# A change to a kernel

A Trainium2 kernel in raw Bass. Each change is traced through the code before it is run; then its result is given, and at the end why.

## The inputs

The reference program's inputs, by name, type and shape:

~~~text
x: float32 [12500, 64]
src: int32 [400000]
dst: int32 [400000]
edge_attr_64: float32 [400000, 64]
edge_type_8: int32 [400000]
node_type_4: int32 [12500]
L0_gnn_W1: float32 [128, 64]
L0_gnn_b1: float32 [64]
L0_gnn_W2: float32 [64, 64]
L0_gnn_b2: float32 [64]
L1_gnn_u: float32 [128, 64]
L1_gnn_W1: float32 [192, 64]
L1_gnn_b1: float32 [64]
L1_gnn_W2: float32 [64, 64]
L1_gnn_b2: float32 [64]
L2_gnn_W_gc: float32 [64, 3]
L2_gnn_b_gc: float32 [1, 3]
L2_gnn_W_lin: float32 [64, 64]
L2_gnn_b_lin: float32 [64]
L3_gnn_Wk: float32 [4, 64, 64]
L3_gnn_Wq: float32 [4, 64, 64]
L3_gnn_Wv: float32 [4, 64, 64]
L3_gnn_Wa: float32 [4, 64, 64]
L3_gnn_rel_att: float32 [4, 8, 16, 16]
L3_gnn_rel_msg: float32 [4, 8, 16, 16]
L3_gnn_rel_pri: float32 [4, 8]
~~~

## The kernel

This version passes the check below. Parts that the changes do not touch are left out, as marked.

~~~python
from contextlib import ExitStack
import concourse.bass as bass
from concourse import mybir
P = 128
SUB = 5
KS = 5
COLS = SUB * KS
F = 64
NB = 7
H, HD, ET, NTY = 4, 16, 8, 4
HR = HD + 1
ROW3 = H * (HR + 1)
# ... lines 13 to 18 stand in the diff
F32 = mybir.dt.float32
BF16 = mybir.dt.bfloat16
I32 = mybir.dt.int32
# ... lines 22 to 24 left out
AX = mybir.AxisListType.X
def spread(ap, n):
    return ap.unsqueeze(len(ap.shape)).broadcast_to([*ap.shape, n])
def spread_mid(ap, n):
    return ap.unsqueeze(1).broadcast_to([ap.shape[0], n, ap.shape[1]])
def rows(table, index):
    return bass.IndirectOffsetOnAxis(ap=index, axis=0)
class Link:
    def __init__(self, eng, sem, base):
        self.eng, self.sem, self.base, self.n = eng, sem, base, 0
# ... lines 35 to 38 left out
def gnn_program(nc, x, src, dst, attr, etype, ntype, w, out):
    N, E = x.shape[0], src.shape[0]
    J = E // P
    CL = J // SUB
    T = J // COLS
    NG = T * KS
    NC = P * SUB
    NT = -(-N // P)
    NP = NT * P
    NBAT = NT // NB
    LAST = N - (NT - 1) * P
    assert E == P * SUB * CL and T * KS == CL and T % 2 == 1 and NT % NB == 0 and NBAT % 2 == 0 and NBAT >= 4
    NPAIR = T * PER
# ... lines 52 to 55 left out
    perm_d = scratch("perm", (E, KEY))
    tab_a = scratch("tab_a", (NP, F))
    tab_b = scratch("tab_b", (NP, F))
# ... lines 59 to 62 left out
    car2 = scratch("car2", (NC + 1, F))
    tab_q = scratch("tab_q", (NP, F))
    tab_t = scratch("tab_t", (NP * ET, 2 * F))
    run3 = scratch("run3", (E, ROW3))
    car3 = scratch("car3", (NC + 1, ROW3))
    def chains(d):
# ... lines 69 to 75 stand in the diff
            return ctx.enter_context(nc.semaphore(name))
        pair = [ctx.enter_context(nc.psum_tensor(f"pair{i}", [P, 1024], F32)) for i in range(2)]
        bank = [ctx.enter_context(nc.psum_tensor(f"bank{i}", [P, 512], F32)) for i in range(4)]
        x_sb = sb("x_sb", [P, NT + NB, F])
        side = sb("side", [P, NT, F])
        src_i = sb("src_i", [P, SUB, CL + KS], I32)
        t_idx = sb("t_idx", [P, SUB, CL + KS], I32)
        cont = sb("cont", [P, SUB, CL + KS])
# ... lines 84 to 86 left out
        ones = sb("ones", [P, P])
# ... lines 88 to 90 left out
        iota_bf = sb("iota_bf", [P, P], BF16)
# ... lines 92 to 102 left out
        fj = sb("fj", [P, NC])
        fjp = sb("fjp", [P, NC])
        nt_i = sb("nt_i", [P, NT], I32)
        nmask = sb("nmask", [P, NTY, NT + 1])
        w_ab = sb("w_ab", [F, 2, F])
        b1_0 = sb("b1_0", [P, F])
# ... lines 109 to 111 left out
        w1u_1 = sb("w1u_1", [F, F])
        u_col = sb("u_col", [F, 1])
        b1_1 = sb("b1_1", [F, 1])
        c_1 = sb("c_1", [F, 1])
# ... lines 116 to 120 left out
        w_kvq = sb("w_kvq", [P, NTY // 2, 3 * F])
        w_a3 = sb("w_a3", [F, NTY, F])
        w_rel = sb("w_rel", [P, ET, 2 * F])
        pri = sb("pri", [F, H, ET])
        cnt = sb("cnt", [P, NT])
# ... lines 126 to 132 stand in the diff
        zeros = sb("zeros", [P, COLS * F], F32, A)
        at = [sb(f"at{i}", [P, SUB, KS, KEY], F32, A) for i in range(2)]
        st_sh = [sb(f"st_sh{i}", [P, SUB, KS], BF16, A) for i in range(2)]
# ... lines 136 to 160 stand in the diff
        prod = [sb(f"prod{i}", [P, SUB, NT], F32, A) for i in range(2)]
        past = sb("past", [NT, NPAIR], F32, A)
        nwork = sb("nwork", [P, 8, NT], F32, A)
        nwork_i = sb("nwork_i", [P, NT], I32, A)
        A.close()
        gi = [sb(f"gi{i}", [P, SUB, KS], I32) for i in range(2)]
# ... lines 167 to 169 left out
        zst = sb("zst", [P, SUB, ROW3])
# ... lines 171 to 207 left out
        xm = [sb(f"xm{i}", [P, NTY, F]) for i in range(2)]
        xmT = [sb(f"xmT{i}", [P, NTY // 2, P]) for i in range(2)]
        kvT = [sb(f"kvT{i}", [P, P]) for i in range(2)]
        trow = [sb(f"trow{i}", [P, ET, 2 * F]) for i in range(2)]
# ... lines 212 to 217 stand in the diff
                                                 ("staged", "tr", "ev", "mm", "a", "b", "a_out")]
        l_out = [sem(f"l_b_out{i}") for i in range(2)]
# ... lines 220 to 226 stand in the diff
        p_oh, p_mm, p_ac, p_zero = [sem("p_" + n) for n in ("onehot", "sums", "added", "zeroed")]
        fr, fr_w, scat = sem("first_rows_in"), sem("first_rows_out"), sem("starts_scattered")
        b_t1, b_p1, b_a, b_s, b_u, b_tr, b_h, b_msg, b_st = [
            sem("b_" + n) for n in ("keep", "open", "side", "run", "sum", "tr", "relu", "msg", "staged")]
        c_t1, c_s, c_st = sem("c_keep"), sem("c_run"), sem("c_staged")
        d_t1, d_q, d_pr, d_ar, d_mp, d_m, d_dm, d_ex, d_wm, d_ta, d_acc, d_st = [
            sem("d_" + n) for n in ("keep", "side", "prod", "score", "open", "max", "diff", "exp", "wmsg",
                                    "decay", "acc", "staged")]
        g_in = [sem(f"gat_in{i}") for i in range(KS)]
        e_in = [sem(f"side_in{i}") for i in range(2)]
        r_out = [sem(f"run_out{i}") for i in range(2)]
        k_tl, k_tr, k_ev, k_fu, k_tb, k_row, k_out, k_sc = [
            sem("k_" + n) for n in ("tails", "tr", "ev", "full", "trback", "rows", "out", "scan")]
        n_st = {c: sem(f"n{c}_staged") for c in "123"}
# ... lines 241 to 247 left out
        ch_pre, ch_k = sem("ch_pre"), sem("ch_k")
# ... lines 249 to 252 left out
        ZR = 9
# ... lines 254 to 258 left out
        def gathered(eng, n, t, k):
            eng.wait_ge(g_in[k], (n * T + t) * (16 * SUB) + 16 * SUB)
        def scattered(eng, t, tp):
            eng.wait_ge(a_sc[tp], t * (8 * COLS) - (0 if tp == 0 else 8 * COLS))
        def all_scattered(eng):
            for tp in range(2):
# ... lines 265 to 270 stand in the diff
                body(t, 1, False)
                body(t + 1, 0, False)
# ... lines 273 to 279 stand in the diff
            (w1_1[:], w["L1_gnn_W1"][0:2 * F, :]), (w1u_1[:], w["L1_gnn_W1"][2 * F:3 * F, :]),
            (u_col[:], col(w["L1_gnn_u"][0])), (b1_1[:], col(w["L1_gnn_b1"])),
            (w2_1[:], w["L1_gnn_W2"]), (b2_1[:], wide(w["L1_gnn_b2"])),
            (w_2[:, 0:F], w["L2_W_lin_T"]), (w_2[:, F:F + 3], w["L2_gnn_W_gc"]),
            (bgc[:], wide(w["L2_gnn_b_gc"][0])), (blin[:], wide(w["L2_gnn_b_lin"])),
        ]
        for ty in range(NTY):
            for i, n in enumerate(("k", "v", "q")):
# ... lines 288 to 295 stand in the diff
                      .rearrange("p a h e -> p (a h) e")))
        W_IN = 16 * len(loads)
        block = ctx.enter_context(nc.Block())
        @block.sync
# ... lines 300 to 325 stand in the diff
                for s in range(SUB):
                    sp.dma_start(at[tp][:, s, :, 0:F], chains(attr)[:, s, bass.ds(t * (KS * F), KS * F)].rearrange(
# ... lines 328 to 334 stand in the diff
            def first_out(n):
                sp.wait_ge(fr, 16 * SUB * (n + 1))
                sp.dma_start(chains(starts_d)[:, :, 0:F], first_rows[:]).then_inc(fr_w, 16)
# ... lines 338 to 341 left out
            def load_block(j, i):
                at_block = sp.value_load(pair_i[0:1, 0, bass.ds(j, 1)], min_val=0, max_val=CL - 1)
                sp.dma_start(blk[i][:].unsqueeze(1), blocks_d[:, bass.ds(at_block, 1)]).then_inc(p_ld[i], 16)
            def edge_io(c, side_done, run_done, run_d, width, with_side):
                def load(t, tp):
                    sp.dma_start(edge0[tp][:].rearrange("p s k f -> p s (k f)"),
                                 chains(starts_d)[:, :, bass.ds(t * (KS * F), KS * F)]).then_inc(e_in[tp], 16)
# ... lines 349 to 351 left out
                def body(t, tp):
                    if c == "b":
                        for i in range(PER):
                            sp.wait_ge(p_mm, t * PER + (i - PER + 1))
                            load_block(t * PER + i, i)
                    if with_side:
                        sp.wait_ge(side_done, t * KS)
                        load(t + 1, 1 - tp)
                    sp.wait_ge(run_done, t * KS)
                    store(t - 1, 1 - tp)
# ... lines 362 to 371 left out
                if c == "b":
                    for i in range(PER):
                        sp.wait_ge(p_mm, (T - 1) * PER + (i - PER + 1))
                        load_block((T - 1) * PER + i, i)
                sp.wait_ge(run_done, (T - 1) * KS)
                store(T - 2, 1)
                sp.wait_ge(run_done, T * KS)
                store(T - 1, 0)
                for tp in range(2):
                    sp.wait_ge(r_out[tp], 16 + 16 * ("bcd".index(c) + 1) * tiles_of(tp))
            def carry_out(n, car, width):
                sp.wait_ge(k_row, n + 1)
                sp.dma_start(car[0:NC, :].rearrange("(c p) f -> p c f", p=P), full[:, :, 0:width]).then_inc(k_out, 16)
                sp.dma_start(car[NC:NC + 1, :], neutral[0:1, 0:width]).then_inc(k_out, 16)
# ... lines 386 to 391 stand in the diff
            def table_out(c, b, table):
                sp.wait_ge(n_use[c], b + 1)
                sp.dma_start(node_tiles(table)[:, bass.ds(b * NB, NB), :], x_sb[:, bass.ds(b * NB, NB), :]
                             ).then_inc(n_out[c], 16)
            with loop(sp, 0, NBAT) as b:
# ... lines 397 to 406 left out
            sp.dma_start(node_tiles(tab_q), side[:]).then_inc(n_out["2"], 16)
# ... lines 408 to 411 left out
            sp.wait_ge(n_use["3"], NBAT)
            sp.dma_start(node_tiles(out[0:N - LAST, :]), x_sb[:, 0:NT - 1, :]).then_inc(o_out, 16)
            sp.dma_start(out[N - LAST:N, :], x_sb[0:LAST, NT - 1, :]).then_inc(o_out, 16)
            sp.wait_ge(o_out, 32)
        @block.gpsimd
        def _(pool):
# ... lines 418 to 429 stand in the diff
                pool.nop(nofuse=True)
                for k in range(KS):
                    pool.wait_ge(a_idx, t * KS + (k + 1))
# ... lines 433 to 440 stand in the diff
                pool.wait_ge(a_done, 1)
                pool.wait_ge(e0_z, 16 * T)
                if n:
# ... lines 444 to 449 left out
                for t in range(NT):
                    pool.indirect_dma_start(starts_d, rows(starts_d, start_x[:, t:t + 1]), side[:, t, :], None,
                                            bounds_check=E - 1, oob_is_err=False).then_inc(scat, 16)
# ... lines 453 to 455 left out
            def gathers(c, table, width, staged, per, used):
                def body(t, tp, first):
                    pool.wait_ge(staged, (t + 1) * per)
                    pool.nop(nofuse=True)
                    for k in range(KS):
                        if not first:
                            pool.wait_ge(used, t * KS + (k - KS + 1))
                            pool.nop(nofuse=True)
                        for s in range(SUB):
                            pool.indirect_dma_start(gat[:, k, s, 0:width], None, table,
                                                    rows(table, gi[tp][:, s, k:k + 1])).then_inc(g_in[k], 16)
# ... lines 467 to 488 left out
            pool.wait_ge(n_out["1"], 16 * NBAT)
# ... lines 490 to 493 left out
                pool.wait_ge(t_o[i], 16 + 8 * NT)
            gathers("d", tab_t, 2 * F, d_st, 3, d_wm)
            node_rows("3", run3, car3, ROW3, 2)
# ... lines 497 to 520 stand in the diff
                act.activation(st_dh[tp][:], d_hi[:, :, cs], ACT.Copy).then_inc(a_st, 1)
                act.activation(st_dl[tp][:], d_lo[:, :, cs], ACT.Copy).then_inc(a_st, 1)
            def key_column(t, tp):
                act.activation(at[tp][:, :, :, AGW], src_i[:, :, bass.ds(t * KS, KS)], ACT.Copy).then_inc(a_col, 1)
# ... lines 525 to 530 stand in the diff
                if not first:
                    act.wait_ge(a_idx, t * KS)
                stage_a(t + 1, 1 - tp)
# ... lines 534 to 540 stand in the diff
                act.activation(ct[tp][:], cont[:, :, cs], ACT.Copy).then_inc(st, 1)
                if with_pen:
                    act.activation(pn[tp][:], cont[:, :, cs], ACT.Copy, bias=-FAR, scale=FAR).then_inc(st, 1)
            act.wait_ge(a_done, 1)
            stage("b", b_st, src_i, 0, 0, True)
# ... lines 546 to 640 left out
            def stage3(b):
# ... lines 642 to 644 left out
                act.activation(cT[0:F, 0:4, :], pair[0][0:F, 0:512].rearrange("p (c n) -> p c n", c=4),
                               ACT.Copy).then_inc(n_a2["3"], 1)
                act.activation(cT[0:F, 4:NB, :], pair[0][0:F, 512:NB * P].rearrange("p (c n) -> p c n", n=P),
                               ACT.Copy).then_inc(n_a2["3"], 1)
# ... lines 649 to 651 left out
        def _(pe):
            def transposes(dst_pair, source, m):
                pe.nop(nofuse=True)
                for i in range(NB):
# ... lines 656 to 673 stand in the diff
                for c in range(NB):
# ... lines 675 to 692 stand in the diff
            def phase_a(t, tp, first):
                for k in range(KS):
                    n, q = t * KS + k, (tp + k) % 2
                    pe.wait_ge(a_oh, n + 1)
                    pe.matmul(acc, up_bf[:], flat(oh_s[q][:]), start=False, stop=False, skip_group_check=True
                              ).then_inc(a_pos, 1)
                    pe.wait_ge(a_od, n * 2 + 2)
                    for s in range(SUB):
                        last = pe.matmul(hist, oh_lo[q][:, s, :], oh_hi[q][:, s, :], start=False, stop=False,
                                         skip_group_check=True)
                    last.then_inc(a_red, 1)
# ... lines 704 to 710 stand in the diff
            pe.matmul(bank[0][:, 0:NT], upper[:], deg[:], start=True, stop=True)
            pe.matmul(bank[1][:, 0:NT], ones[:], deg[:], start=True, stop=True).then_inc(a_hist, 1)
            pe.wait_ge(a_end, 1)
            pe.transpose(bank[2][0:NT, 0:P], ends[:, 3, :], ident[:]).then_inc(a_hist, 1)
            pe.wait_ge(a_end, 2)
            for o in range(0, NPAIR, 512):
                n = min(512, NPAIR - o)
                last = pe.matmul(pair[0][:, o:o + n], ones[0:NT, :], past[:, o:o + n], start=True, stop=True)
            last.then_inc(a_hist, 1)
# ... lines 720 to 743 left out
            def bucket_sums(j, i, early):
# ... lines 745 to 747 left out
                for s in range(SUB):
                    last = pe.matmul(pair[i % 2][:, 0:AGW], ohb[i % 2][:, s, :], blk[i][:, s, 0:AGW],
# ... lines 750 to 762 left out
            def carry(n, width, parts):
                pe.wait_ge(k_tl, n + 1)
                for j in range(parts):
                    for s in range(SUB):
                        last = pe.transpose(pair[j][0:width, s * P:(s + 1) * P], tails[:, s, j, 0:width], ident[:])
                last.then_inc(k_tr, 1)
                pe.wait_ge(k_fu, n + 1)
                for j in range(parts):
                    for c in range(SUB):
                        last = pe.transpose(bank[j][:, c * width:(c + 1) * width],
# ... lines 773 to 775 left out
            with loop(pe, 0, NBAT) as b:
# ... lines 777 to 784 left out
                for i in range(NB):
                    last = pe.matmul(bank[0][:, i * F:(i + 1) * F], hTn[:, i, :], w2_1[:], start=True, stop=True)
                last.then_inc(n_m["1"], 1)
            carry(1, F, 1)
            with loop(pe, 0, NBAT) as b:
# ... lines 790 to 792 left out
                for i in range(NB):
                    last = pe.matmul(bank[0][:, i * (F + 3):(i + 1) * (F + 3)], cT[0:F, i, :], w_2[:],
                                     start=True, stop=True)
                last.then_inc(n_m["2"], 1)
            def xm_T(n, i):
                pe.wait_ge(tv, n + 1)
                pe.nop(nofuse=True)
                for a in range(2):
                    last = pe.transpose(bank[i][:, a * P:(a + 1) * P],
                                        xm[i][:, 2 * a:2 * a + 2, :].rearrange("p a f -> p (a f)"), ident[:])
                last.then_inc(tp1, 1)
            def project(n, i):
# ... lines 805 to 807 left out
                for a in range(2):
                    last = pe.matmul(pair[0][:, 512:512 + F], xmT[i][:, a, :], w_kvq[:, a, 2 * F:3 * F],
# ... lines 810 to 813 left out
            with loop(pe, 0, NT - 1, 2) as n:
                for i in range(2):
# ... lines 816 to 818 left out
                    for g in range(2):
                        last = pe.matmul(pair[1][:, g * 512:(g + 1) * 512], kvT[i][:],
# ... lines 821 to 826 left out
            with loop(pe, 0, NBAT) as b:
# ... lines 828 to 830 left out
                for i in range(NB):
                    o = pair[1][:, i * 256:(i + 1) * 256] if i < 4 else pair[0][:, (i - 4) * 256:(i - 3) * 256]
                    last = pe.matmul(o, cT[0:F, i, :], w_a3[:].rearrange("p a f -> p (a f)"),
                                     start=True, stop=True)
                last.then_inc(n_m["3"], 1)
        @block.vector
        def _(v):
            TT = v.tensor_tensor
            TS = v.tensor_scalar
            tokens = iter(range(20))
            def token():
                i = next(tokens)
# ... lines 843 to 854 stand in the diff
                    token().then_inc(q, 16)
            token().then_inc(ta3, 2)
            token().then_inc(l_a, 1)
            v.memset(ones[:], 1.0).then_inc(cst_v, 1)
            for i in range(2):
                v.memset(at[i][:, :, :, F:F + 1], 1.0).then_inc(pre, 1)
            v.memset(zero_bf[:], 0.0).then_inc(pre, 1)
            v.memset(eps_c[:], LN_EPS).then_inc(pre, 1)
# ... lines 863 to 930 stand in the diff
            v.wait_ge(ch_pre, link.n)
            link(TT(base[:, 0, :], ends[:, 1, :], ends[:, 0, :], ALU.subtract))
# ... lines 933 to 941 stand in the diff
                n = t * KS + k
                if not (first and k < 2):
                    v.wait_ge(a_adv, n - 1)
                TT(oh_s[q][:], spread_mid(iota_bf[:, 0:NT], SUB), spread(st_sh[tp][:, :, k], NT), ALU.is_equal
# ... lines 946 to 952 left out
            def positions(t, tp, k, first):
# ... lines 954 to 958 left out
                TT(prod[q][:], bank[3][:, 0:SUB * NT].rearrange("p (s h) -> p s h", s=SUB), oh_s[q][:], ALU.mult
                   ).then_inc(a_prod, 1)
# ... lines 961 to 981 stand in the diff
            W = lambda i: nwork[:, i, :]
            link(v.tensor_copy(W(0), bank[1][:, 0:NT]))
            v.tensor_tensor_scan(W(1), ones[:, 0:NT], W(0), 0.0, ALU.mult, ALU.add).then_inc(ch_pre, 1)
            link.n += 1
            v.wait_ge(ch_pre, link.n)
            link(TT(W(1), W(1), W(0), ALU.subtract))
# ... lines 988 to 1009 left out
            TT(U(3), U(2), hcol[:, 0:NT], ALU.add).then_inc(a_end, 1)
            v.wait_ge(a_hist, 3)
            link(v.tensor_copy(endT[:], bank[2][0:NT, 0:1]))
            TS(past[:], jj[0:NT, :], endT[:, 0:1], None, ALU.is_gt).then_inc(a_end, 1)
            v.wait_ge(a_hist, 4)
            link(TS(lo_of[:], pair[0][:, 0:NPAIR], float(P), None, ALU.mult))
            link(TT(past[0:1, :], jj[0:1, :], pair[0][0:1, 0:NPAIR], ALU.subtract))
            link(TS(pair_i[0:1, 0, :], past[0:1, :], float(CL - 1), None, ALU.min))
# ... lines 1018 to 1023 stand in the diff
            v.wait_ge(wprep2, NTY + 1)
            token().then_inc(a_done, 1)
# ... lines 1026 to 1029 left out
            def open_max(t, tp, k, first):
                TT(p1[:], previous(tp, k, F, first), spread(pn[tp][:, :, k], F), ALU.add).then_inc(b_p1, 1)
# ... lines 1032 to 1337 left out
~~~

## The check

Each version is built for the chip and then run in the instruction-level simulator with its race detector on. The run must end, and the outputs must be finite and agree with the reference within bounds. A version can fail by a data race, a semaphore race, a deadlock, NaN or inf, wrong values, a read of memory that it has not written, or a refusal by the build. The simulator fills memory that was never written with NaN and refuses most reads of bytes that still belong to an earlier tile.

## Change 1, to the kernel above

~~~diff
--- before.py
+++ after.py
@@ -13,6 +13,8 @@
 AGW = F + 1
 KEY = F + 2
 PER = 6
+GRP, CHUNK = 5, 125
+HIS, LOS = 13, 8
 LN_EPS = 1e-5
 FAR = 1.0e30
 SKIP = 1.0e6
@@ -69,7 +71,7 @@
         return d.rearrange("(p s i) f -> p s (i f)", p=P, s=SUB)
     def node_tiles(d):
         return d.rearrange("(t p) f -> p t f", p=P)
-    with ExitStack() as ctx, ExitStack() as ctx_a, ExitStack() as ctx_e, ExitStack() as ctx_b, ExitStack() as ctx_p, ExitStack() as ctx_l:
+    with ExitStack() as ctx, ExitStack() as ctx_a, ExitStack() as ctx_e, ExitStack() as ctx_b, ExitStack() as ctx_p:
         def sb(name, shape, dt=F32, stack=ctx):
             return stack.enter_context(nc.sbuf_tensor(name, shape, dt))
         def sem(name):
@@ -126,7 +128,6 @@
         lo_of = sb("lo_of", [P, NPAIR])
         pair_i = sb("pair_i", [1, 2, NPAIR], I32)
         A = ctx_a
-        dst_i = sb("dst_i", [P, SUB, CL], I32, A)
         s_hb = sb("s_hb", [P, SUB, CL + KS], BF16, A)
         d_hi = sb("d_hi", [P, SUB, CL + KS], U8, A)
         d_lo = sb("d_lo", [P, SUB, CL + KS], U8, A)
@@ -136,25 +137,30 @@
         st_dh = [sb(f"st_dh{i}", [P, SUB, KS], BF16, A) for i in range(2)]
         st_dl = [sb(f"st_dl{i}", [P, SUB, KS], BF16, A) for i in range(2)]
         ag_idx = [sb(f"ag_idx{i}", [P, KS, SUB], I32, A) for i in range(2)]
-        hits = [sb(f"hits{i}", [P, CL], BF16, A) for i in range(SUB)]
         hcol = sb("hcol", [P, P], F32, A)
         cntp = sb("cntp", [P, SUB, NT], F32, A)
         base = sb("base", [P, SUB, NT], F32, A)
         ends = sb("ends", [P, 4, NT], F32, A)
         ends_i = sb("ends_i", [P, NT], I32, A)
-        jj = sb("jj", [P, NPAIR], F32, A)
+        jj = sb("jj", [P, NPAIR], I32, A)
         endT = sb("endT", [NT, 1], F32, A)
-        L = ctx_l
-        joins_i = sb("joins_i", [1, 2, NC], I32, L)
-        joins = sb("joins", [1, 2, NC], F32, L)
-        rat = sb("rat", [F, ET, F], F32, L)
-        jj_i = sb("jj_i", [P, NPAIR], I32, L)
-        part_i = sb("part_i", [P, SUB, CL], I32, ctx_p)
-        ctx_p.close()
-        xst = sb("xst", [P, NB, F], F32, L)
-        bst = [sb(f"bst{i}", [P, NB, F], F32, L) for i in range(2)]
-        xTs = [sb(f"xTs{i}", [F, NB, P], F32, L) for i in range(2)]
-        L.close()
+        C = ctx_p
+        dst_i = sb("dst_i", [P, SUB, CL], I32, C)
+        part_i = sb("part_i", [P, SUB, CL], I32, C)
+        of_hi = [sb(f"of_hi{i}", [P, CHUNK, HIS], BF16, C) for i in range(2)]
+        of_lo = [sb(f"of_lo{i}", [P, CHUNK, LOS], BF16, C) for i in range(2)]
+        own_c = sb("own_c", [GRP * HIS, GRP], F32, C)
+        own_h = sb("own_h", [GRP * HIS, HIS], F32, C)
+        joint = sb("joint", [GRP * HIS, SUB, GRP, LOS], F32, C)
+        by_lo = sb("by_lo", [GRP * HIS, SUB, LOS], F32, C)
+        by_h = sb("by_h", [GRP * HIS, SUB, HIS * LOS], F32, C)
+        C.close()
+        joins_i = sb("joins_i", [1, 2, NC], I32, A)
+        joins = sb("joins", [1, 2, NC], F32, A)
+        rat = sb("rat", [F, ET, F], F32, A)
+        xst = sb("xst", [P, NB, F], F32, A)
+        bst = [sb(f"bst{i}", [P, NB, F], F32, A) for i in range(2)]
+        xTs = [sb(f"xTs{i}", [F, NB, P], F32, A) for i in range(2)]
         oh_s = [sb(f"oh_s{i}", [P, SUB, NT], BF16, A) for i in range(2)]
         oh_lo = [sb(f"oh_lo{i}", [P, SUB, P], BF16, A) for i in range(2)]
         oh_hi = [sb(f"oh_hi{i}", [P, SUB, NT], BF16, A) for i in range(2)]
@@ -212,6 +218,7 @@
         sel = sb("sel", [P, NB, F])
         ids_in, w_in, x_in, oob_in = sem("ids_in"), sem("w_in"), sem("x_in"), sem("joins_in")
         pre, prep_m, wprep2, prep_x = sem("pre"), sem("prep_m"), sem("wprep2"), sem("parts_done")
+        cst_c = sem("cst_c")
         cst_p, cst_v, zeroed, prep, wprep = sem("cst_p"), sem("cst_v"), sem("zeroed"), sem("prep"), sem("wprep")
         e0_z = sem("starts_zeroed")
         l_st, l_tr, l_ev, l_mm, l_a, l_b, l_ao = [sem("l_" + n) for n in
@@ -220,7 +227,7 @@
         a_st, a_col, a_cnt, a_sum, a_base, a_init, a_oh, a_od, a_pos, a_prod, a_adv, a_red, a_idx, a_hist, a_pre, a_done = [
             sem("a_" + n) for n in ("staged", "key_column", "counted", "totals", "base", "start", "onehot", "onehot_dst",
                                     "ranks", "prod", "advance", "hist_step", "index", "hist", "prefix", "indices")]
-        a_tab, a_end = sem("a_pair_tables"), sem("a_ends")
+        a_tab, a_end, a_ctm = sem("a_pair_tables"), sem("a_ends"), sem("a_count_sums")
         a_ld = [sem(f"a_ld{i}") for i in range(2)]
         a_sc = [sem(f"a_scat{i}") for i in range(2)]
         p_ld = [sem(f"p_block{i}") for i in range(PER)]
@@ -265,6 +272,17 @@
                 eng.wait_ge(a_sc[tp], 16 * COLS * ((T + 1 - tp) // 2))
         def loop(eng, *bounds):
             return nc.Fori(*bounds, engines=(eng.engine,), hint_back_edge=True)
+        def with_products(eng, body, products):
+            for t in range(2):
+                body(t, t, t == 0)
+                products(t, t)
+            for first, last, more in ((2, NBAT - 1, True), (NBAT, T - 2, False)):
+                with loop(eng, first, last, 2) as t:
+                    for i in range(2):
+                        body(t + i, i, False)
+                        if more:
+                            products(t + i, i)
+            body(T - 1, 0, False)
         def each_iteration(eng, body):
             body(0, 0, True)
             with loop(eng, 1, T - 1, 2) as t:
@@ -273,7 +291,8 @@
         wide = lambda v: v.rearrange("(a n) -> a n", a=1).partition_broadcast(P).rearrange("p a n -> p (a n)")
         col = lambda v: v.rearrange("(n a) -> n a", a=1)
         W1, W2 = w["L0_gnn_W1"], w["L0_gnn_W2"]
-        loads = [
+        late = [(rat[h * HD:(h + 1) * HD, :, h * HD:(h + 1) * HD], w["L3_rel_att_T"][h]) for h in range(H)]
+        loads = late + [
             (w_ab[:, 0, :], W1[0:F, :]), (w_ab[:, 1, :], W1[F:2 * F, :]),
             (w2_0[0:F, 0, :], W2), (w2_0[F:P, 1, :], W2),
             (b1_0[:], wide(w["L0_gnn_b1"])), (b2_0[:], wide(w["L0_gnn_b2"])),
@@ -288,8 +307,6 @@
                 loads.append((w_kvq[ty % 2 * F:ty % 2 * F + F, ty // 2, i * F:(i + 1) * F], w[f"L3_gnn_W{n}"][ty]))
             loads.append((w_a3[:, ty, :], w["L3_gnn_Wa"][ty]))
         for h in range(H):
-            hs = slice(h * HD, (h + 1) * HD)
-            loads.append((rat[hs, :, hs], w["L3_rel_att_T"][h]))
             loads.append((w_rel[F + h * HD:F + (h + 1) * HD, :, F + h * HD:F + (h + 1) * HD],
                           w["L3_gnn_rel_msg"][h].rearrange("e d o -> d e o")))
         loads.append((pri[:], w["L3_gnn_rel_pri"].rearrange("(a h) e -> a h e", a=1).partition_broadcast(F)
@@ -300,26 +317,17 @@
         def _(sp):
             ids = lambda v: v.rearrange("(p s i) -> p s i", p=P, s=SUB)
             sp.dma_start(dst_i[:], ids(dst)).then_inc(ids_in, 16)
-            sp.wait_ge(zeroed, ZR)
             sp.dma_start(src_i[:, :, 0:CL], ids(src)).then_inc(ids_in, 16)
             sp.dma_start(t_idx[:, :, 0:CL], ids(etype)).then_inc(ids_in, 16)
+            sp.wait_ge(zeroed, ZR)
             sp.dma_start(x_sb[:, 0:NT - 1, :], node_tiles(x[0:N - LAST, :])).then_inc(x_in, 16)
             sp.dma_start(x_sb[0:LAST, NT - 1, :], x[N - LAST:N, :]).then_inc(x_in, 16)
             with nc.allow_non_contiguous_dma("small index rows"):
                 sp.dma_start(nt_i[:, 0:NT - 1], ntype[0:N - LAST].rearrange("(t p) -> p t", p=P)).then_inc(x_in, 16)
                 sp.dma_start(nt_i[0:LAST, NT - 1:NT], ntype[N - LAST:N].rearrange("(p a) -> p a", a=1)).then_inc(x_in, 16)
-                dv = dst.rearrange("(q i) -> q i", i=CL)
-                sp.dma_start(joins_i[0:1, 0, :], dv[:, 0:1].rearrange("q a -> a q")).then_inc(oob_in, 16)
-                sp.dma_start(joins_i[0:1, 1, :], dv[:, CL - 1:CL].rearrange("q a -> a q")).then_inc(oob_in, 16)
             with nc.allow_non_contiguous_dma("weights"):
-                for d, s in loads:
+                for d, s in loads[len(late):]:
                     sp.dma_start(d, s).then_inc(w_in, 16)
-            with loop(sp, 0, NBAT - 1, 2) as b:
-                for i in range(2):
-                    sp.wait_ge(l_b, b + (i + 1))
-                    sp.dma_start(node_tiles(tab_b)[:, bass.ds((b + i) * NB, NB), :], bst[i][:]).then_inc(l_out[i], 16)
-            sp.wait_ge(l_a, NBAT + 1)
-            sp.dma_start(node_tiles(tab_a), side[:]).then_inc(l_ao, 16)
             def load_attr(t, tp, first):
                 if not first:
                     scattered(sp, t, tp)
@@ -328,7 +336,22 @@
                         "p (k f) -> p k f", k=KS)).then_inc(a_ld[tp], 16)
             load_attr(0, 0, True)
             load_attr(1, 1, True)
-            with loop(sp, 2, T - 1, 2) as t:
+            sp.wait_ge(prep_x, 2)
+            with nc.allow_non_contiguous_dma("weights and small index rows"):
+                for d, s in late:
+                    sp.dma_start(d, s).then_inc(w_in, 16)
+                dv = dst.rearrange("(q i) -> q i", i=CL)
+                sp.dma_start(joins_i[0:1, 0, :], dv[:, 0:1].rearrange("q a -> a q")).then_inc(oob_in, 16)
+                sp.dma_start(joins_i[0:1, 1, :], dv[:, CL - 1:CL].rearrange("q a -> a q")).then_inc(oob_in, 16)
+            with loop(sp, 0, NBAT - 1, 2) as b0:
+                for i in range(2):
+                    b = b0 + i
+                    load_attr(b0 + (i + 2), i, False)
+                    sp.wait_ge(l_b, b + 1)
+                    sp.dma_start(node_tiles(tab_b)[:, bass.ds(b * NB, NB), :], bst[i][:]).then_inc(l_out[i], 16)
+            sp.wait_ge(l_a, NBAT + 1)
+            sp.dma_start(node_tiles(tab_a), side[:]).then_inc(l_ao, 16)
+            with loop(sp, NBAT + 2, T - 1, 2) as t:
                 load_attr(t, 0, False)
                 load_attr(t + 1, 1, False)
             load_attr(T - 1, 0, False)
@@ -386,6 +409,8 @@
             sp.wait_ge(a_st, 3 * (T + 1))
             sp.wait_ge(a_col, T + 1)
             sp.wait_ge(a_tab, 1)
+            for i in range(2):
+                sp.wait_ge(l_out[i], 16 + 8 * NBAT)
             all_scattered(sp)
             edge_io("b", b_a, b_s, run0, F, True)
             carry_out(0, car0, F)
@@ -418,12 +443,24 @@
             pool.memset(ident[:], 0.0).then_inc(cst_p, 1)
             pool.memset(upper[:], 1.0).then_inc(cst_p, 1)
             pool.iota(iota_i[:], [[1, P]], base=0, channel_multiplier=0).then_inc(cst_p, 1)
-            pool.iota(jj_i[:], [[1, NPAIR]], base=0, channel_multiplier=0).then_inc(cst_p, 1)
+            pool.iota(jj[:], [[1, NPAIR]], base=0, channel_multiplier=0).then_inc(cst_p, 1)
             pool.wait_ge(cst_p, 4)
             pool.affine_select(out=ident[:], in_=ident[:], compare_op=ALU.not_equal, fill=1.0, base=0,
                                pattern=[[-1, P]], channel_multiplier=1).then_inc(cst_p, 1)
             pool.affine_select(out=upper[:], in_=upper[:], compare_op=ALU.is_ge, fill=0.0, base=-1,
                                pattern=[[1, P]], channel_multiplier=-1).then_inc(cst_p, 1)
+            pool.memset(own_c[:], 1.0).then_inc(cst_c, 1)
+            pool.memset(own_h[:], 0.0).then_inc(cst_c, 1)
+            pool.wait_ge(cst_c, 2)
+            pool.affine_select(out=own_c[:], in_=own_c[:], compare_op=ALU.is_ge, fill=0.0, base=0,
+                               pattern=[[-HIS, GRP]], channel_multiplier=1).then_inc(cst_c, 1)
+            pool.wait_ge(cst_c, 3)
+            pool.affine_select(out=own_c[:], in_=own_c[:], compare_op=ALU.is_ge, fill=0.0, base=HIS - 1,
+                               pattern=[[HIS, GRP]], channel_multiplier=-1).then_inc(cst_c, 1)
+            for c in range(GRP):
+                pool.wait_ge(cst_c, 4 + c)
+                pool.affine_select(out=own_h[:], in_=own_h[:], compare_op=ALU.not_equal, fill=1.0, base=-HIS * c,
+                                   pattern=[[-1, HIS]], channel_multiplier=1).then_inc(cst_c, 1)
             def scatter(t, tp, first):
                 pool.wait_ge(a_ld[tp], t * (8 * SUB) + (16 * SUB if tp == 0 else 8 * SUB))
                 pool.wait_ge(a_col, t + 1)
@@ -433,8 +470,8 @@
                     pool.nop(nofuse=True)
                     for s in range(SUB):
                         pool.indirect_dma_start(
-                            perm_d, rows(perm_d, ag_idx[tp][:, k, s:s + 1]), at[tp][:, s, k, :], None,
-                            bounds_check=E - 1, oob_is_err=True).then_inc(a_sc[tp], 16)
+                            perm_d, rows(perm_d, ag_idx[tp][:, k, s:s + 1]), at[tp][:, s, k, :], None
+                            ).then_inc(a_sc[tp], 16)
             each_iteration(pool, scatter)
             def to_starts(n, table, table_ready, ready):
                 pool.wait_ge(table_ready, ready)
@@ -497,24 +534,19 @@
         @block.scalar
         def _(act):
             act.wait_ge(zeroed, ZR)
-            act.wait_ge(x_in, 64)
             def stage_x(b):
                 act.activation(xst[:], x_sb[:, bass.ds(b * NB, NB), :], ACT.Copy).then_inc(l_st, 1)
-            act.wait_ge(prep_x, 1)
-            stage_x(0)
-            with loop(act, 0, NBAT - 1, 2) as b0:
-                for i in range(2):
-                    b = b0 + i
-                    act.wait_ge(l_tr, b + 1)
-                    stage_x(b + 1)
-                    act.activation(xTs[i][:, 0:4, :], pair[0][0:F, 0:512].rearrange("p (c n) -> p c n", c=4),
-                                   ACT.Copy).then_inc(l_ev, 1)
-                    act.activation(xTs[i][:, 4:NB, :], pair[0][0:F, 512:512 + (NB - 4) * P]
-                                   .rearrange("p (c n) -> p c n", n=P), ACT.Copy).then_inc(l_ev, 1)
-                    act.wait_ge(l_mm, b + 1)
-                    act.wait_ge(l_out[i], b * 8 + (16 if i == 0 else 8))
-                    act.activation(bst[i][:], pair[1][:, 0:NB * P].rearrange("p (c n) -> p c n", n=P)[:, :, F:2 * F],
-                                   ACT.Copy).then_inc(l_b, 1)
+            def products(b, i):
+                act.wait_ge(l_tr, b + 1)
+                stage_x(b + 1)
+                act.activation(xTs[i][:, 0:4, :], pair[0][0:F, 0:512].rearrange("p (c n) -> p c n", c=4),
+                               ACT.Copy).then_inc(l_ev, 1)
+                act.activation(xTs[i][:, 4:NB, :], pair[0][0:F, 512:512 + (NB - 4) * P]
+                               .rearrange("p (c n) -> p c n", n=P), ACT.Copy).then_inc(l_ev, 1)
+                act.wait_ge(l_mm, b + 1)
+                act.wait_ge(l_out[i], b * 8 + (16 if i == 0 else 8))
+                act.activation(bst[i][:], pair[1][:, 0:NB * P].rearrange("p (c n) -> p c n", n=P)[:, :, F:2 * F],
+                               ACT.Copy).then_inc(l_b, 1)
             def stage_a(t, tp):
                 cs = bass.ds(t * KS, KS)
                 act.activation(st_sh[tp][:], s_hb[:, :, cs], ACT.Copy).then_inc(a_st, 1)
@@ -525,6 +557,9 @@
             act.wait_ge(prep, 1)
             stage_a(0, 0)
             key_column(0, 0)
+            act.wait_ge(x_in, 64)
+            act.wait_ge(prep_x, 2)
+            stage_x(0)
             def phase_a(t, tp, first):
                 act.dma_start(starts_d.rearrange("(p j) f -> p (j f)", p=P)[:, bass.ds(t * (COLS * F), COLS * F)],
                               zeros[:]).then_inc(e0_z, 16)
@@ -534,7 +569,7 @@
                 if not first:
                     scattered(act, t + 1, 1 - tp)
                 key_column(t + 1, 1 - tp)
-            each_iteration(act, phase_a)
+            with_products(act, phase_a, products)
             def stage(c, st, index, t, tp, with_pen):
                 cs = bass.ds(t * KS, KS)
                 act.activation(gi[tp][:], index[:, :, cs], ACT.Copy).then_inc(st, 1)
@@ -656,18 +691,19 @@
                     last = pe.transpose(dst_pair[0:m, i * P:(i + 1) * P], source[:, i, 0:m], ident[:])
                 return last
             pe.wait_ge(cst_v, 3)
-            pe.wait_ge(pre, 8)
-            pe.wait_ge(wprep, 2)
-            for e in range(ET):
-                last = pe.matmul(bank[0][0:F, e * F:(e + 1) * F], rat[:, e, :], rat[:, e, :], start=True, stop=True)
-            last.then_inc(prep_m, 1)
-            pe.matmul(bank[1][0:F, 0:1], w1u_1[:], u_col[:], start=True, stop=True).then_inc(prep_m, 1)
-            pe.wait_ge(wprep, 3)
-            for o in range(0, NC, 512):
-                n = min(512, NC - o)
-                last = pe.matmul(pair[0][:, o:o + n], ones[0:1, :], joins[0:1, 0, o:o + n], start=True, stop=True)
-            last.then_inc(prep_m, 1)
-            pe.wait_ge(wprep, 5)
+            pe.wait_ge(pre, 7)
+            def weights():
+                pe.wait_ge(wprep, 2)
+                for e in range(ET):
+                    last = pe.matmul(bank[0][0:F, e * F:(e + 1) * F], rat[:, e, :], rat[:, e, :], start=True, stop=True)
+                last.then_inc(prep_m, 1)
+                pe.matmul(bank[1][0:F, 0:1], w1u_1[:], u_col[:], start=True, stop=True).then_inc(prep_m, 1)
+                pe.wait_ge(wprep, 3)
+                for o in range(0, NC, 512):
+                    n = min(512, NC - o)
+                    last = pe.matmul(pair[0][:, o:o + n], ones[0:1, :], joins[0:1, 0, o:o + n], start=True, stop=True)
+                last.then_inc(prep_m, 1)
+                pe.wait_ge(wprep, 5)
             def x_products(b, i):
                 pe.wait_ge(l_ev, b * 2 + 2)
                 pe.wait_ge(l_a, b + 1)
@@ -675,18 +711,29 @@
                     last = pe.matmul(pair[1][:, c * P:(c + 1) * P], xTs[i][:, c, :],
                                      w_ab[:].rearrange("p a f -> p (a f)"), start=True, stop=True)
                 last.then_inc(l_mm, 1)
-            with loop(pe, 0, NBAT - 1, 2) as b0:
-                for i in range(2):
-                    pe.wait_ge(l_st, b0 + (i + 1))
-                    transposes(pair[0], xst, F).then_inc(l_tr, 1)
-                    x_products(b0 + i, i)
-            pe.wait_ge(l_a, NBAT + 1)
+            def products(b, i):
+                if isinstance(b, int) and b == 0:
+                    weights()
+                pe.wait_ge(l_st, b + 1)
+                transposes(pair[0], xst, F).then_inc(l_tr, 1)
+                x_products(b, i)
             hist = bank[2][:, 0:NT]
             pe.matmul(hist, zero_bf[:], zero_bf[:, 0:NT], start=True, stop=False, skip_group_check=True)
             acc = bank[3][:, 0:SUB * NT]
             flat = lambda v: v.rearrange("p s h -> p (s h)")
-            pe.wait_ge(a_cnt, SUB * NT)
-            pe.matmul(bank[1][:, 0:SUB * NT], ones[:], flat(cntp[:]), start=True, stop=True).then_inc(a_sum, 1)
+            for s in range(SUB):
+                counts = bank[1][0:GRP * HIS, s * (GRP * LOS):(s + 1) * (GRP * LOS)]
+                for c in range(CL // CHUNK):
+                    n = s * (CL // CHUNK) + c
+                    pe.wait_ge(a_cnt, 2 * n + 2)
+                    for g in range(0, CHUNK, GRP):
+                        last = pe.matmul(counts, of_hi[n % 2][:, g:g + GRP, :].rearrange("p c h -> p (c h)"),
+                                         of_lo[n % 2][:, g:g + GRP, :].rearrange("p c h -> p (c h)"),
+                                         start=c == 0 and g == 0, stop=c == CL // CHUNK - 1 and g == CHUNK - GRP)
+                    last.then_inc(a_ctm, 1)
+            pe.wait_ge(a_cnt, 2 * SUB * (CL // CHUNK) + 1)
+            pe.matmul(bank[0][:, 0:SUB * NT].rearrange("p (s h) -> p s h", s=SUB), ones[0:GRP * HIS, :],
+                      by_h[:, :, 0:NT], start=True, stop=True).then_inc(a_sum, 1)
             pe.wait_ge(a_base, 1)
             pe.matmul(acc, ones[0:1, :], flat(base[0:1]), start=True, stop=False, skip_group_check=True
                       ).then_inc(a_init, 1)
@@ -704,7 +751,7 @@
                     pe.wait_ge(a_prod, n + 1)
                     pe.matmul(acc, lo_bf[:], flat(oh_s[q][:]), start=False, stop=False, skip_group_check=True
                               ).then_inc(a_adv, 1)
-            each_iteration(pe, phase_a)
+            with_products(pe, phase_a, products)
             pe.matmul(hist, zero_bf[:], zero_bf[:, 0:NT], start=False, stop=True,
                       skip_group_check=True).then_inc(a_hist, 1)
             pe.wait_ge(a_pre, 1)
@@ -843,12 +890,12 @@
                 return v.memset(marks[:, i:i + 1], 0.0)
             v.memset(zeros[:], 0.0).then_inc(zeroed, 1)
             v.memset(x_sb[:, NT - 1:NT + NB, :], 0.0).then_inc(zeroed, 1)
-            v.memset(rat[:], 0.0).then_inc(zeroed, 1)
             v.memset(w_rel[:], 0.0).then_inc(zeroed, 1)
             v.memset(w2_0[:], 0.0).then_inc(zeroed, 1)
-            v.memset(src_i[:], 0).then_inc(zeroed, 1)
-            v.memset(t_idx[:], 0).then_inc(zeroed, 1)
-            v.memset(cont[:], 0.0).then_inc(zeroed, 1)
+            v.memset(src_i[:, :, CL:CL + KS], 0).then_inc(zeroed, 1)
+            v.memset(t_idx[:, :, CL:CL + KS], 0).then_inc(zeroed, 1)
+            v.memset(cont[:, :, CL:CL + KS], 0.0).then_inc(zeroed, 1)
+            v.memset(cont[:, :, 0:1], 0.0).then_inc(zeroed, 1)
             v.memset(nt_i[:], 0).then_inc(zeroed, 1)
             for sems in (r_out, t_o, l_out):
                 for q in sems:
@@ -863,68 +910,53 @@
             v.memset(end_x[:], 0).then_inc(pre, 1)
             v.memset(nmask[:, :, NT:NT + 1], 0.0).then_inc(pre, 1)
             v.memset(car_x[:], 0).then_inc(pre, 1)
-            v.memset(joins[:], 0.0).then_inc(pre, 1)
-            v.wait_ge(pre, 8)
+            v.wait_ge(pre, 7)
             link = Link(v, ch_pre, 0)
             v.wait_ge(cst_p, 6)
             v.tensor_copy(idn_bf[:], ident[:]).then_inc(cst_v, 1)
             v.tensor_copy(iota_bf[:], iota_i[:]).then_inc(cst_v, 1)
             link(v.tensor_copy(hcol[:], iota_i[:]))
-            link(v.tensor_copy(jj[:], jj_i[:]))
             link(v.tensor_copy(up_bf[:], upper[:]))
             link(TS(lo_bf[:], upper[:], -1.0, 1.0, ALU.mult, ALU.add))
             v.wait_ge(zeroed, ZR)
             v.wait_ge(ids_in, 48)
-            for ids_, mask, op, parts in ((src_i, 7, ALU.logical_shift_right, s_hb),
-                                          (dst_i, 7, ALU.logical_shift_right, d_hi),
-                                          (dst_i, 127, ALU.bitwise_and, d_lo)):
-                link(TS(part_i[:], ids_[:, :, 0:CL], mask, None, op))
+            def part(parts, ids_, *ops):
+                link(TS(part_i[:], ids_[:, :, 0:CL], *ops))
                 link(v.tensor_copy(parts[:, :, 0:CL], part_i[:]))
+            for parts in (s_hb, d_hi, d_lo):
                 link(v.memset(parts[:, :, CL:CL + KS], 0))
+            part(d_hi, src_i, 10, None, ALU.logical_shift_right)
+            part(d_lo, src_i, 7, LOS - 1, ALU.logical_shift_right, ALU.bitwise_and)
+            part(s_hb, src_i, 7, None, ALU.logical_shift_right)
+            for s in range(SUB):
+                for c in range(CL // CHUNK):
+                    n, cols_ = s * (CL // CHUNK) + c, slice(c * CHUNK, (c + 1) * CHUNK)
+                    if n >= 2:
+                        v.wait_ge(a_ctm, n - 1)
+                    TT(of_hi[n % 2][:], spread_mid(iota_bf[:, 0:HIS], CHUNK), spread(d_hi[:, s, cols_], HIS), ALU.is_equal
+                       ).then_inc(a_cnt, 1)
+                    TT(of_lo[n % 2][:], spread_mid(iota_bf[:, 0:LOS], CHUNK), spread(d_lo[:, s, cols_], LOS), ALU.is_equal
+                       ).then_inc(a_cnt, 1)
+            v.wait_ge(a_ctm, SUB * (CL // CHUNK))
+            v.wait_ge(cst_c, 4 + GRP)
+            for s in range(SUB):
+                link(TT(joint[:, s], bank[1][0:GRP * HIS, s * (GRP * LOS):(s + 1) * (GRP * LOS)]
+                        .rearrange("p (c l) -> p c l", c=GRP), spread(own_c[:], LOS), ALU.mult))
+            link(v.tensor_reduce(by_lo[:], joint[:].rearrange("p s c l -> p s l c"), AX, ALU.add))
+            for s in range(SUB):
+                link(TT(by_h[:, s].rearrange("p (h l) -> p h l", h=HIS), spread_mid(by_lo[:, s], HIS), spread(own_h[:], LOS),
+                        ALU.mult))
+            token().then_inc(a_cnt, 1)
+            part(d_hi, dst_i, 7, None, ALU.logical_shift_right)
+            part(d_lo, dst_i, 127, None, ALU.bitwise_and)
             TT(cont[:, :, 1:CL], dst_i[:, :, 1:CL], dst_i[:, :, 0:CL - 1], ALU.is_equal).then_inc(prep, 1)
             link(v.tensor_copy(first_i[:], dst_i[:, :, 0]))
             link(TS(part_i[:], src_i[:, :, 0:CL], float(ET), None, ALU.mult))
             link(TT(t_idx[:, :, 0:CL], part_i[:], t_idx[:, :, 0:CL], ALU.add))
-            token().then_inc(prep_x, 1)
-            v.wait_ge(w_in, W_IN)
-            link(TT(w_ab[:, 0, :], w_ab[:, 0, :], w_ab[:, 1, :], ALU.subtract))
-            link(TS(pri[:], pri[:], 1.0 / float(HD) ** 0.5, None, ALU.mult))
-            v.wait_ge(x_in, 64)
-            for ty in range(NTY):
-                TS(nmask[:, ty, 0:NT], nt_i[:], float(ty), None, ALU.is_equal).then_inc(wprep2, 1)
-            token().then_inc(wprep, 2)
-            v.wait_ge(oob_in, 32)
-            link(TT(joins[0:1, 0, 1:NC], joins_i[0:1, 0, 1:NC], joins_i[0:1, 1, 0:NC - 1], ALU.is_equal))
-            link(TT(joins[0:1, 1, :], joins_i[0:1, 0, :], joins_i[0:1, 1, :], ALU.is_equal))
-            link(TT(joins[0:1, 0, :], joins[0:1, 0, :], joins[0:1, 1, :], ALU.mult))
-            token().then_inc(wprep, 1)
-            v.wait_ge(prep_m, 3)
-            TT(w_rel[0:F, :, 0:F].rearrange("p e (h d) -> p e h d", h=H),
-               bank[0][0:F, :].rearrange("p (e h d) -> p e h d", e=ET, h=H),
-               spread(pri[:].rearrange("p h e -> p e h"), HD), ALU.mult).then_inc(wprep, 1)
-            TT(c_1[:], bank[1][0:F, 0:1], b1_1[:], ALU.add).then_inc(wprep2, 1)
-            link(v.tensor_copy(fj[:], pair[0][:, 0:NC]))
-            TS(fjp[:], fj[:], 1.0, FAR, ALU.subtract, ALU.mult).then_inc(wprep, 1)
-            def count(b, first):
-                for i in range(NB):
-                    h = b * NB + i
-                    for s in range(SUB):
-                        if not (first and i == 0):
-                            v.wait_ge(a_cnt, h * SUB + (s + 1 - SUB))
-                        TS(hits[s][:], s_hb[:, s, 0:CL], hcol[:, bass.ds(h, 1)], 0.0, ALU.is_equal, ALU.add,
-                           accum_out=cntp[:, s, bass.ds(h, 1)]).then_inc(a_cnt, 1)
-            def side_rows(b):
-                v.wait_ge(l_b, b + 1)
-                TT(side[:, bass.ds(b * NB, NB), :],
-                   pair[1][:, 0:NB * P].rearrange("p (c n) -> p c n", n=P)[:, :, 0:F],
-                   spread_mid(b1_0[:], NB), ALU.add).then_inc(l_a, 1)
-            count(0, True)
-            side_rows(0)
-            with loop(v, 1, NBAT) as b:
-                count(b, False)
-                side_rows(b)
             v.wait_ge(a_sum, 1)
-            link(v.tensor_copy(cntp[:], bank[1][:, 0:SUB * NT].rearrange("p (s h) -> p s h", s=SUB)))
+            v.memset(rat[:], 0.0).then_inc(prep_x, 1)
+            v.memset(joins[:], 0.0).then_inc(prep_x, 1)
+            link(v.tensor_copy(cntp[:], bank[0][:, 0:SUB * NT].rearrange("p (s h) -> p s h", s=SUB)))
             link(v.tensor_reduce(ends[:, 0, :], cntp[:].rearrange("p s h -> p h s"), AX, ALU.add))
             v.tensor_tensor_scan(ends[:, 1, :], ones[:, 0:NT], ends[:, 0, :], 0.0, ALU.mult, ALU.add).then_inc(ch_pre, 1)
             link.n += 1
@@ -933,9 +965,33 @@
             for s in range(1, SUB):
                 link(TT(base[:, s, :], base[:, s - 1, :], cntp[:, s - 1, :], ALU.add))
             token().then_inc(a_base, 1)
-            v.wait_ge(l_a, NBAT + 1)
-            for i in range(2):
-                v.wait_ge(l_out[i], 16 + 8 * NBAT)
+            def weights():
+                v.wait_ge(w_in, W_IN)
+                link(TT(w_ab[:, 0, :], w_ab[:, 0, :], w_ab[:, 1, :], ALU.subtract))
+                link(TS(pri[:], pri[:], 1.0 / float(HD) ** 0.5, None, ALU.mult))
+                v.wait_ge(x_in, 64)
+                for ty in range(NTY):
+                    TS(nmask[:, ty, 0:NT], nt_i[:], float(ty), None, ALU.is_equal).then_inc(wprep2, 1)
+                token().then_inc(wprep, 2)
+                v.wait_ge(oob_in, 32)
+                link(TT(joins[0:1, 0, 1:NC], joins_i[0:1, 0, 1:NC], joins_i[0:1, 1, 0:NC - 1], ALU.is_equal))
+                link(TT(joins[0:1, 1, :], joins_i[0:1, 0, :], joins_i[0:1, 1, :], ALU.is_equal))
+                link(TT(joins[0:1, 0, :], joins[0:1, 0, :], joins[0:1, 1, :], ALU.mult))
+                token().then_inc(wprep, 1)
+                v.wait_ge(prep_m, 3)
+                TT(w_rel[0:F, :, 0:F].rearrange("p e (h d) -> p e h d", h=H),
+                   bank[0][0:F, :].rearrange("p (e h d) -> p e h d", e=ET, h=H),
+                   spread(pri[:].rearrange("p h e -> p e h"), HD), ALU.mult).then_inc(wprep, 1)
+                TT(c_1[:], bank[1][0:F, 0:1], b1_1[:], ALU.add).then_inc(wprep2, 1)
+                link(v.tensor_copy(fj[:], pair[0][:, 0:NC]))
+                TS(fjp[:], fj[:], 1.0, FAR, ALU.subtract, ALU.mult).then_inc(wprep, 1)
+            def side_rows(b, i):
+                if isinstance(b, int) and b == 0:
+                    weights()
+                v.wait_ge(l_b, b + 1)
+                TT(side[:, bass.ds(b * NB, NB), :],
+                   pair[1][:, 0:NB * P].rearrange("p (c n) -> p c n", n=P)[:, :, 0:F],
+                   spread_mid(b1_0[:], NB), ALU.add).then_inc(l_a, 1)
             v.wait_ge(a_init, 1)
             def compare(t, tp, k, first):
                 q = (tp + k) % 2
@@ -961,21 +1017,16 @@
                 v.wait_ge(a_prod, n + 1)
                 with nc.allow_low_precision(reason="one whole number of each row is not zero"):
                     v.tensor_reduce(ag_idx[tp][:, k, :], prod[q][:], AX, ALU.add).then_inc(a_idx, 1)
-            def phase_a(t, tp, first, opening):
+            def phase_a(t, tp, first):
                 v.wait_ge(a_st, t * 3 + 3)
-                if not opening:
+                if not isinstance(t, int) or t >= 2:
                     scattered(v, t, tp)
                 for k in range(KS):
                     compare(t, tp, k, first)
                     if k:
                         positions(t, tp, k - 1, first)
                 positions(t, tp, KS - 1, first)
-            phase_a(0, 0, True, True)
-            phase_a(1, 1, False, True)
-            with loop(v, 2, T - 1, 2) as t:
-                phase_a(t, 0, False, False)
-                phase_a(t + 1, 1, False, False)
-            phase_a(T - 1, 0, False, False)
+            with_products(v, phase_a, side_rows)
             v.wait_ge(a_hist, 1)
             v.tensor_copy(deg[:], bank[2][:, 0:NT]).then_inc(a_pre, 1)
             v.wait_ge(a_hist, 2)
@@ -1018,6 +1069,8 @@
             TS(pair_i[0:1, 1, :], pair[0][0:1, 0:NPAIR], float(NT - 1), None, ALU.min).then_inc(a_tab, 1)
             v.wait_ge(a_tab, 1)
             all_scattered(v)
+            for i in range(2):
+                v.wait_ge(l_out[i], 16 + 8 * NBAT)
             link(v.memset(cnt[:], 0.0))
             link(v.memset(zst[:], 0.0))
             link(v.memset(cur[:], 0.0))
~~~

### Trace

1. The diff, in its order.
- Constants GRP, CHUNK, HIS and LOS appear; ctx_l goes.
- SBUF: dst_i leaves the front of A. `hits` goes and jj becomes I32. Stack C holds dst_i, part_i, of_hi, of_lo, own_c, own_h, joint, by_lo and by_h. After C closes, joins_i, joins, rat, xst, bst, xTs, oh_*, prod, past and nwork take its bytes.
- Semaphores cst_c and a_ctm are new. `with_products` is new.
- SP: id loads precede the zeroed wait; rat and joins_i loads wait for prep_x 2; tab_b stores mix with load_attr; l_out waits are added.
- Pool: jj iota, own_c and own_h; the scatter loses its `bounds_check` and `oob_is_err` arguments.
- ACT, PE and VectorE: layer-0 products move into phase A; counting becomes matmuls on bank[1] and bank[0].

2. Counted semaphores. zeroed receives zeros, x_sb, w_rel, w2_0, src_i, t_idx, cont twice and nt_i: 9, equal to ZR. pre receives two at memsets, zero_bf, eps_c, end_x, nmask and car_x: 7, and both printed waits say 7. cst_c: 2 memsets, 2 selects on own_c, 5 on own_h: 9 = `4 + GRP`. Tokens: one added for a_cnt, one dropped for prep_x. Each closes.

3. Narrowed memsets. Does any id column lose its value? src_i and t_idx columns 0:CL come by DMA, and CL:CL+KS by memset, which are disjoint, so the early DMA needs no wait. cont column 0 and the tail are memset, and `cont[:, :, 1:CL]` is computed. All bytes have a writer.

4. Does the new count compute the same numbers? With the 104 histogram slots covering NT (98 is consistent with the asserts), src>>10 is at most 12 and `(src>>7)&7` is below 8. One matmul has lhsT [128, 65], rhs [128, 40] and output bank[1][0:65, 40s:40s+40], so s=4 ends at column 200. The row is 13c+h and the column 8c'+l; only c=c' is wanted. own_c keeps p-13c>=0 and 12+13c-p>=0, exactly that block. The reduction over c leaves by_lo; own_h is 1 at p-13c=h. by_h puts by_lo at 8h+l, and ones[0:65] sums the 65 rows. The result on every partition is the chain's total per high part, as the old ones matmul gave. Output is 5*98=490 fp32, inside one bank.

5. Accumulation flags. Each s opens with start and closes before the next. The Trainium skill's PSUM page says first_mm clears bits over the bank and quadrants, not data. Group s=0 is finished when s=1 clears, so its sums stay. Held-open hist and acc are in bank[2] and bank[3], which no product matmul touches.

6. Handshake of of_hi and of_lo. Chunk n=0 raises a_cnt to 2 and PE waits 2. At n=2 VectorE waits a_ctm 1, chunk 0 finished. At n=24 PE waits 50 and VectorE waits 23. Then VectorE waits for all chunks before reading bank[1]; PE waits 51, the token behind by_h. No bank collision opens.

7. Overlay, taking CL=625: dst_i fills 0 to 12500, part_i to 25000, of_hi to 31500, of_lo to 35500, the rest to about 38600. joins_i, joins and rat end at 12288, xst at 14080, bst at 17664, xTs at 24832, then oh_s, oh_lo, oh_hi and prod to 35232. Could the joins_i DMA overwrite dst_i while it is read? SP waits `prep_x, 2`, raised by memsets that VectorE issues after cont, first_i and t_idx. The Trainium skill calls the VectorE queue strict FIFO, and linked operations with waits lie between. xst is written by ACT after the same wait. of_* bytes are reused after a_ctm, and by_h bytes after a_sum. The rat memset precedes the rat DMA through prep_x as well. Closed.

8. Loop coverage, NBAT=14 and T=125: bodies 0 and 1, then 2..13 with products, then 14..123 without, then 124. Products cover 0..13. SP loads 0, 1, then b+2 for b=0..13 (2..15), then 16..123 and 124. Parity holds throughout: T-1 goes to slot 0.

9. Can the interleaving lock? After body 0, PE waits wprep 2; VectorE reaches weights() after its body 0 and needs w_in. The late DMAs need only prep_x, and load_attr(0) and load_attr(1) do not wait. wprep then goes 2, 3, with prep_m 3 between, 4 and 5. PE transposes; ACT evicts; l_mm, l_b 1 and l_a 2 follow. For b=4, ACT waits l_out[0] 48, meaning store 2, which SP issues after load_attr(4), which needs tile 2 scattered; that precedes. For b=13, l_out[1] 112 needs store 11, behind load_attr(13) and the scatter of tile 11. The final value is 128 = 16+8*14. No cycle.

10. Product hazards. x_products waits l_a b+1, so VectorE and ACT have both read the former pair[1]; side_rows waits l_b, so those two do not read one bank together. pair[0] is rewritten after x_products waited l_ev 2b+2. weights() reads pair[0] for fj before wprep 5. bank[0] held cntp totals, copied by a linked operation before weights() starts. xst is overwritten only after l_tr. b=13 stages x_sb columns 98..104, zeroed.

11. Operands. jj in I32 goes into a comparison and a subtraction with fp32 output; the engine converts integers to fp32 and values under 750 are exact. Likewise U8 d_hi against bf16 iota. Shift then and are both integer operations. Both SBUF inputs start in partition 0. The index itself must be in range, which the same rank sums give.

12. Release of A. Later tensors reuse bst and zeros bytes. VectorE waits both l_out totals before clearing cnt, zst and cur, and a_done follows, which ACT awaits; SP waits too. zeros has moved within A, and pool waits e0_z, but whether another early writer lands there depends on left-out allocations; no printed line shows a conflict. SBUF need shrinks as hits goes and dst_i joins the overlay.

13. The riskiest new access is the joins_i, rat and xst write over dst_i and part_i; `sp.wait_ge(prep_x, 2)` and ACT's equal wait close it. The remaining doubt is the moved zeros buffer. The forecast is that the version passes.

Verdict before the run: it passes the check (chance of passing: 75 in 100).

### Result

The version failed with a data race.

~~~text
RaceCondition: Single-core race (core 0)
WRITE(zst) without proper synchronization with prior op READ(s_hb) which is Activation instruction #683, but this WRITE is only synchronized with Activation instructions through #681.
Prior Instruction I-3704 : ACT Activation wait:S[a_index]>=620 out=[dt.bfloat16@st_sh1_set:[[25, 128], [1, 25]]] in=[dt.bfloat16@s_hb_set+625:[[3150, 128], [630, 5], [1, 5]], 0, 1, 0] func=ActivationFunctionType.Copy  update:S[a_staged]++1
Current Instruction I-6959 : DVE Memset wait:S[ch_pre]>=73 out=[dt.float32@zst_set:[[360, 128], [1, 360]]] mode=Const constant=0  update:S[ch_pre]++1
~~~

## Trying a fix

VectorE's memset of `zst` may overwrite `s_hb` while ACT still reads it. `a_index>=620` is 124*KS, and offset 625 is T*KS, so I-3704 is the first copy of `stage_a(125, 1)`, issued by `phase_a` at t=124. VectorE's last wait there is `a_st` 375, but that stage raises it to 378; `all_scattered` does not cover it. Moving `dst_i` out of the front of `A` put `s_hb` under `zst`, where `dst_i` had stood. Step 12 checked only bst and zeros. A repair must order VectorE's clears after ACT's last staging and key column: `a_st` 3*(T+1), `a_col` T+1, as SP has it. The moved `zeros` is likewise read by ACT-issued DMAs until `e0_z` is 16*T, unseen by VectorE at its clears. Waiting at the release mends all clears and keeps the overlay.

~~~diff
--- before.py
+++ after.py
@@ -410,4 +410,5 @@
             sp.wait_ge(a_col, T + 1)
             sp.wait_ge(a_tab, 1)
+            sp.wait_ge(e0_z, 16 * T)
             for i in range(2):
                 sp.wait_ge(l_out[i], 16 + 8 * NBAT)
@@ -1069,4 +1070,7 @@
             TS(pair_i[0:1, 1, :], pair[0][0:1, 0:NPAIR], float(NT - 1), None, ALU.min).then_inc(a_tab, 1)
             v.wait_ge(a_tab, 1)
+            v.wait_ge(a_st, 3 * (T + 1))
+            v.wait_ge(a_col, T + 1)
+            v.wait_ge(e0_z, 16 * T)
             all_scattered(v)
             for i in range(2):
~~~

ACT makes 126 stagings of three copies and 126 key columns, so the waits for 378 and 126 are exact; 125 zero stores give `e0_z` 2000. None of these needs anything that VectorE or SP does after the new waits, so no deadlock opens, and no space is used. The named race closes. A further overlay conflict with a left-out tensor or a wrong value in the new counting could have been hidden, which is the remaining risk. Chance of passing: 82 in 100.

The patched version passed the check.

The pass confirms that the named race is gone; the patched version was not run on a chip. VectorE's `a_st` wait cures the fault and keeps the overlay. The try's "must" goes too far for the key column: the read in the message is a staging copy, which `a_st` counts, while the last key column reads `src_i` and writes `at`. Whether one of VectorE's clears meets `at` rests on left-out lines, so the `a_col` wait is a precaution that no run tested alone. VectorE's `e0_z` wait adds more order than the message calls for: whether `zeros` lies under a VectorE write rests on left-out lines. It gives up any overlap of the last zero stores with the clears. No other printed place needs the mend.

## Why change 1 failed

The rule is that a write to reused bytes must be ordered after every earlier read and write of them; in the message the missing order is after a read. Before the change the same memset was shielded by placement. `dst_i` (12500 bytes per partition) came first in A, and with the same base `zst` ended below 7740, inside it, where ACT has no printed read.

On a chip the named pair could reach at most the staged values for tile 125, which no printed `compare` uses. Whether ACT's unordered writes into `st_*` and `at` could harm later tensors is not settled.

The trace in hindsight. Step 12 took `a_done` as protection, though that token comes after the memsets and holds back ACT's later work, not its earlier reads. It never listed the last readers of the tensor now first in A.

Step 8 ran bodies up to 124 but did not expand `stage_a(t + 1, ...)` to tile 125. The printed SP line `sp.wait_ge(a_st, 3 * (T + 1))` shows the full total, and VectorE had no such line. The three left-out lines between `gi` and `zst` hide the exact overlap, but the missing order was visible.

Step 7's byte totals recount correctly, yet it examined only the overlay on stack C. Step 13 ranked that overlay as the riskiest access and kept its doubt for `zeros`, which is not the buffer in the message.

To carry over. When a change moves tensors within a released stack, list which tensors now lie under the later allocations. Check that each write to the reused bytes is ordered, directly or through other waits, after the earlier reads and writes of them, including a prefetch one trip past the end.
